# A change to a kernel

A Trainium2 kernel in Tile for eight cores. Each change is traced through the code before it is run; then its result is given, and at the end why.

## The inputs

From the reference program:

~~~python
kernel_name = 'mk_seq_postln_d1_jaxref_r8_bf8921'
_drawn_inputs = setup_float32
def setup_float32(seed: int=0):
    np.random.seed(seed)
    _w = jnp.asarray
    def _L0_attn_setup():
        import jax, jax.numpy as jnp
        import numpy as np
        DIM = 128
        HEADS = 16
        DIM_HEAD = 64
        key = jax.random.key(0)
        ks = jax.random.split(key, 6)
        inner = HEADS * DIM_HEAD
        s = lambda fan_in: 1.0 / np.sqrt(fan_in)
        return {'x': jax.random.normal(ks[0], (4, 512, DIM), dtype=jnp.float32), 'W_qkv': jax.random.normal(ks[1], (DIM, inner * 3), dtype=jnp.float32) * s(DIM), 'W_f': jax.random.normal(ks[2], (DIM_HEAD, DIM_HEAD), dtype=jnp.float32) * s(DIM_HEAD), 'b_f': jax.random.normal(ks[3], (DIM_HEAD,), dtype=jnp.float32) * 0.01, 'W_out': jax.random.normal(ks[4], (inner, DIM), dtype=jnp.float32) * s(inner), 'b_out': jax.random.normal(ks[5], (DIM,), dtype=jnp.float32) * 0.01}
    _L0_attn_in = _L0_attn_setup()
    def _L0_ffn_setup():
        import jax, jax.numpy as jnp
        import numpy as np
        NUM_EXPERTS = 8
        TOP_K = 2
        key = jax.random.key(0)
        ks = jax.random.split(key, 6)
        B, S, D, F = (2, 256, 128, 512)
        E = NUM_EXPERTS
        sd = 1.0 / np.sqrt(D)
        sf = 1.0 / np.sqrt(F)
        return {'x': jax.random.normal(ks[0], (B, S, D), dtype=jnp.float32), 'gate_w': jax.random.normal(ks[1], (E, D), dtype=jnp.float32) * sd, 'w1': jax.random.uniform(ks[2], (F, E, D), dtype=jnp.float32, minval=-sd, maxval=sd), 'b1': jax.random.uniform(ks[3], (E, F), dtype=jnp.float32, minval=-sd, maxval=sd), 'w2': jax.random.uniform(ks[4], (D, E, F), dtype=jnp.float32, minval=-sf, maxval=sf), 'b2': jax.random.uniform(ks[5], (E, D), dtype=jnp.float32, minval=-sf, maxval=sf)}
    _L0_ffn_in = _L0_ffn_setup()
    _d = {'L0_attn_x': _L0_attn_in['x'], 'L0_attn_W_qkv': _L0_attn_in['W_qkv'], 'L0_attn_W_f': _L0_attn_in['W_f'], 'L0_attn_b_f': _L0_attn_in['b_f'], 'L0_attn_W_out': _L0_attn_in['W_out'], 'L0_attn_b_out': _L0_attn_in['b_out'], 'L0_ffn_gate_w': _L0_ffn_in['gate_w'], 'L0_ffn_w1': _L0_ffn_in['w1'], 'L0_ffn_b1': _L0_ffn_in['b1'], 'L0_ffn_w2': _L0_ffn_in['w2'], 'L0_ffn_b2': _L0_ffn_in['b2']}
    _x0 = _d['L0_attn_x']
    _d['L0_attn_x'] = jax.random.normal(jax.random.fold_in(jax.random.key(0), 1), (8, 512, 128), dtype=_x0.dtype)
    del _x0
    return _d
def setup_float32(seed=0):
    import zlib
    import numpy as np
    out = dict(_drawn_inputs(seed))
    spreads = {}
    factors = {'L0_attn_b_f': 8.0, 'L0_attn_b_out': 4.464, 'L0_ffn_b1': 7.025, 'L0_ffn_b2': 4.959}
    for name, (base, spread) in spreads.items():
        noise = np.random.default_rng([zlib.crc32(name.encode()), seed]).standard_normal(out[name].shape)
        drawn = base * np.exp(spread * noise) if base else spread * noise
        out[name] = jnp.asarray(drawn.astype(out[name].dtype))
    for name, factor in factors.items():
        out[name] = (out[name] * factor).astype(out[name].dtype)
    return out
def setup_inputs():
    return {k: jnp.asarray(v).astype(jnp.bfloat16) for k, v in setup_float32(0).items()}
~~~

## The kernel

This version passes the check below.

~~~python
import concourse.bass as bass
from concourse import mybir
from concourse.masks import make_identity
from collections import deque
from contextlib import ExitStack
F32 = mybir.dt.float32
BF = mybir.dt.bfloat16
A = mybir.ActivationFunctionType
ALU = mybir.AluOpType
AX = mybir.AxisListType
def input_shard_spec():
    return {"L0_attn_x": (("core_a", "core_b", "hbm"), None, None)}
def kernel(tc, ins, outs):
    nc = tc.nc
    x = ins["L0_attn_x"]
    wqkv = ins["L0_attn_W_qkv"]
    wf = ins["L0_attn_W_f"]
    bfv = ins["L0_attn_b_f"]
    wo = ins["L0_attn_W_out"]
    bo = ins["L0_attn_b_out"]
    gw = ins["L0_ffn_gate_w"]
    w1 = ins["L0_ffn_w1"]
    b1 = ins["L0_ffn_b1"]
    w2 = ins["L0_ffn_w2"]
    b2 = ins["L0_ffn_b2"]
    out = outs[0]
    ET = mybir.EngineType
    with ExitStack() as st:
        cp = st.enter_context(tc.sbuf_pool(name="const", bufs=1))
        wk = st.enter_context(tc.sbuf_pool(name="work", bufs=3))
        sm = st.enter_context(tc.sbuf_pool(name="small", bufs=2))
        pp = st.enter_context(tc.psum_pool(name="pp", bufs=1))
        bankA = [pp.tile([128, 1024], F32, name=f"ba{i}") for i in range(2)]
        bankB = [pp.tile([128, 512], F32, name=f"bb{i}") for i in range(4)]
        ring = {"a": 0, "b": 0}
        def C(shape, dt, name):
            return cp.tile(shape, dt, name=name)
        def PA():
            ring["a"] += 1
            return bankA[(ring["a"] - 1) % 2]
        def PB():
            ring["b"] += 1
            return bankB[(ring["b"] - 1) % 4]
        def T16(p, n):
            return p[:].bitcast(BF)[:, 0:n * 128].rearrange("p (t c) -> p t c", t=n)
        xtm = C([128, 4, 128], BF, "xtm")
        xT = C([128, 4, 128], BF, "xT")
        xTn = C([128, 4, 128], BF, "xTn")
        wqkT = C([128, 16, 128], BF, "wqkT")
        wf2 = C([128, 64], BF, "wf2")
        w1n = C([128, 4, 8, 128], BF, "w1n")
        w1s = C([128, 8, 4, 128], BF, "w1s")
        wv = C([128, 1024], BF, "wv")
        wos = C([128, 8, 128], BF, "wos")
        w2T = C([128, 32, 128], BF, "w2T")
        w1T = C([128, 4096], BF, "w1T")
        brep = C([128, 128], BF, "brep")
        nb = C([128, 64], BF, "nb")
        bx = C([128, 2], F32, "bx")
        b512 = C([128, 1], F32, "b512")
        borep = C([128, 128], BF, "borep")
        b2p = C([128, 128], BF, "b2p")
        bgp = C([128, 128], BF, "bgp")
        bgs = C([128, 128], BF, "bgs")
        gwT = C([128, 8], BF, "gwT")
        cst = C([128, 128], BF, "cst")
        ones = C([128, 1], BF, "ones")
        ident = C([128, 128], BF, "ident")
        warm = C([128, 8], F32, "warm")
        wrm = C([128, 128], BF, "wrm")
        sel = C([128, 2], F32, "sel")
        mh = C([128, 4], F32, "mh")
        rec = C([128, 64], BF, "rec")
        kvT = C([128, 8, 128], BF, "kvT")
        x1m = C([128, 4, 129], BF, "x1m")
        gatep = C([128, 4, 128], BF, "gatep")
        wqf = C([128, 2048], BF, "wqf")
        kp = C([128, 4, 1024], BF, "kp")
        qp = C([128, 8, 512], BF, "qp")
        qs = C([128, 8, 512], BF, "qs")
        Kd = C([128, 8, 2], BF, "Kd")
        gt = C([128, 1024], BF, "gt")
        rn = C([128, 64], F32, "rn")
        M = C([128, 8, 128], BF, "M")
        x1T = C([128, 4, 128], BF, "x1T")
        acc = C([128, 4, 128], F32, "acc")
        accb = C([128, 4, 128], F32, "accb")
        gate = C([128, 4, 8], F32, "gate")
        of = C([128, 4, 128], BF, "of")
        every = [C([64, 8, 2, 128], BF, f"every{h}") for h in range(4)]
        ms = st.enter_context(ExitStack())
        ms.enter_context(tc.manual_schedule(engines={ET.PE, ET.Activation, ET.DVE, ET.Pool, ET.SP}))
        nc.sync.dma_start(out=wqkT[:, 8:16, :], in_=wqkv[:, 1024:2048], transpose=True)
        nc.scalar.dma_start(out=wf2[:], in_=wf[:, :].unsqueeze(0).broadcast_to([2, 64, 64]))
        nc.scalar.dma_start(out=xtm[:], in_=x[0].rearrange("(p t) c -> p t c", t=4))
        nc.vector.memset(warm[:], 0.0)
        nc.scalar.activation(warm[:], warm[:], A.Gelu_apprx_tanh)
        nc.vector.memset(wrm[:], 0.0)
        nc.vector.memset(cst[:], 1.0 / 128)
        nc.vector.memset(ones[:], 1.0)
        nc.vector.memset(bgp[:], 0.0)
        nc.vector.memset(bgs[:], 0.0)
        nc.vector.memset(b2p[:], 0.0)
        nc.gpsimd.dma_start(out=brep[:], in_=bfv[:].unsqueeze(0).unsqueeze(0).broadcast_to([128, 2, 64]))
        make_identity(nc, ident[:])
        nc.gpsimd.dma_start(out=bgp[0:32, :], in_=b1[:, :].rearrange("e (t f) -> (e t) f", f=128))
        nc.gpsimd.dma_start(out=bgp[32:40, :], in_=gw[:, :])
        nc.gpsimd.dma_start(out=borep[:], in_=bo[:].unsqueeze(0).broadcast_to([128, 128]))
        nc.gpsimd.dma_start(out=b2p[0:8, :], in_=b2[:, :])
        nc.sync.dma_start(out=wqkT[:, 0:8, :], in_=wqkv[:, 0:1024], transpose=True)
        w1r = w1[:, :, :].rearrange("(t p) e d -> p t e d", p=128)
        for h in range(2):
            nc.sync.dma_start(out=w1n[:, :, 4 * h:4 * h + 4, :], in_=w1r[:, :, 4 * h:4 * h + 4, :])
        nc.sync.dma_start(out=wv[:], in_=wqkv[:, 2048:3072])
        nc.sync.dma_start(out=wos[:], in_=wo[:, :].rearrange("(j p) c -> p j c", p=128))
        nc.vector.memset(sel[:], 0.0)
        nc.vector.memset(sel[0:64, 0:1], 1.0)
        nc.vector.memset(sel[64:128, 1:2], 1.0)
        nc.vector.memset(mh[:], -0.5)
        nc.vector.memset(kvT[:], 0.0)
        nc.vector.memset(x1m[:], 1.0)
        nc.vector.memset(gatep[:], 0.0)
        pw = bankB[3]
        for i in range(27):
            nc.tensor.matmul(pw[:, 0:128], wrm[:], wrm[:], start=True, stop=True)
        wqf4 = wqf[:].rearrange("p (g j r d) -> p g r j d", g=2, r=2, d=64)
        def fold(g, dst):
            for b in range(8):
                for r in range(2):
                    rs = slice(64 * r, 64 * r + 64)
                    nc.tensor.matmul(dst[r][:, b * 64:(b + 1) * 64], wqkT[rs, g * 8 + b, :], wf2[rs, :], start=True, stop=True)
        pfk = [bankB[0], bankB[1]]
        fold(1, pfk)
        pbc = bankB[3]
        nc.tensor.matmul(pbc[:, 0:1], brep[:], cst[:, 0:1], start=True, stop=True)
        nc.vector.tensor_scalar(nb[:], brep[:, 0:64], -1.0, None, ALU.mult)
        pxt = T16(bankB[2], 4)
        for t in range(4):
            nc.tensor.transpose(pxt[:, t], xtm[:, t], ident[:])
        pfk4 = [p[:].rearrange("p (j d) -> p j d", j=8) for p in pfk]
        nc.scalar.activation(wqf4[:, 1, 0, 0:4], pfk4[0][:, 0:4], A.Copy)
        nc.scalar.activation(wqf4[:, 1, 0, 4:8], pfk4[0][:, 4:8], A.Copy)
        nc.vector.tensor_copy(wqf4[:, 1, 1, 0:4], pfk4[1][:, 0:4])
        for t in range(4):
            nc.tensor.matmul(pbc[:, 1:2], xtm[:, t], ones[:], start=(t == 0), stop=(t == 3))
        nc.vector.tensor_copy(bx[:], pbc[:, 0:2])
        bcol, xcol = bx[:, 0:1], bx[:, 1:2]
        nc.vector.tensor_copy(xT[:], pxt)
        nc.vector.tensor_copy(wqf4[:, 1, 1, 4:8], pfk4[1][:, 4:8])
        for m in range(2):
            nc.gpsimd.tensor_copy(
                xTn[:, 2 * m:2 * m + 2].rearrange("p o (r q) -> p o r q", r=2),
                xT[:, 2 * m:2 * m + 2].rearrange("p r (q o) -> p o r q", o=2))
        xT2 = xTn[:].rearrange("p t n -> p (t n)")
        nc.gpsimd.tensor_copy(bgs[0:32, :], bgp[0:32, :])
        nc.gpsimd.tensor_tensor(bgs[32:40, 1:128], bgp[32:40, 0:127], bgp[32:40, 127:128].broadcast_to([8, 127]), ALU.subtract)
        for i in range(4):
            nc.tensor.matmul(bankA[1][:, 0:128], wrm[:], wrm[:], start=True, stop=True)
        pfq = bankA[0]
        fold(0, [pfq[:, 0:512], pfq[:, 512:1024]])
        pfq4 = pfq[:].rearrange("p (r j d) -> p r j d", r=2, d=64)
        for hj in range(2):
            nc.scalar.activation(wqf4[:, 0, :, 4 * hj:4 * hj + 4], pfq4[:, :, 4 * hj:4 * hj + 4], A.Copy)
        nb8 = nb[:].unsqueeze(1).broadcast_to([128, 8, 64])
        def ksum(g, t):
            for j in range(4 * g, 4 * g + 4):
                nc.tensor.matmul(pks[:, 4 * j + t:4 * j + t + 1], kp[:, t, j * 128:(j + 1) * 128], ones[:], start=True, stop=True)
        def GT(g, *ts):
            for t in ts:
                nc.tensor.matmul(pG[g][:, 0:512], xtm[:, t], kp[:, t, g * 512:(g + 1) * 512], start=(t == 0), stop=(t == 3))
        def gt_ev(g):
            nc.vector.scalar_tensor_tensor(
                gt[:, g * 512:(g + 1) * 512].rearrange("p (h d) -> p h d", h=8), brep[:, 0:64].unsqueeze(1).broadcast_to([128, 8, 64]), xcol,
                pG[g][:].rearrange("p (h d) -> p h d", h=8), ALU.mult, ALU.add)
        def kq_k(i, b):
            g, t = divmod(i, 4)
            pk = bankB[b]
            nc.tensor.matmul(pk[:], xT[:, t], wqf[:, 1024 + g * 512:1024 + (g + 1) * 512], start=True, stop=True)
            nc.vector.tensor_tensor(
                kp[:, t, g * 512:(g + 1) * 512].rearrange("p (h d) -> p h d", h=8),
                pk[:].rearrange("p (h d) -> p h d", h=8), nb8, ALU.max)
        def kq_q(i):
            pq = bankA[(i + 1) % 2]
            for j in (2 * i, 2 * i + 1):
                nc.tensor.matmul(pq[:, 512 * (j % 2):512 * (j % 2) + 512], wqf[:, j * 128:(j + 1) * 128], xT2, start=True, stop=True)
            nc.scalar.activation(qp[:, 2 * i:2 * i + 2].rearrange("p j n -> p (j n)"), pq[:], A.Relu, bias=bcol)
        def dummy(n):
            for i in range(n):
                nc.tensor.matmul(bankA[1][:, 0:128], wrm[:], wrm[:], start=True, stop=True)
        pG = [bankB[3], bankB[1]]
        kq_k(0, 0)
        kq_k(1, 2)
        kq_k(2, 1)
        kq_q(0)
        kq_k(3, 0)
        kq_q(1)
        pbg = T16(bankB[3], 1)[:, 0]
        nc.tensor.transpose(pbg, bgs[:], ident[:])
        nc.vector.tensor_copy(w1s[:, :, :, 0:1].rearrange("p e t o -> p (e t o)"), pbg[:, 0:32])
        nc.vector.tensor_copy(gwT[:], pbg[:, 32:40])
        kq_k(4, 2)
        kq_k(5, 1)
        kq_q(2)
        GT(0, 0, 1)
        kq_k(6, 0)
        GT(0, 2)
        kq_k(7, 2)
        GT(0, 3)
        gt_ev(0)
        kq_q(3)
        pks = bankB[0][:, 0:32]
        for t in range(4):
            ksum(0, t)
        GT(1, 0, 1)
        for t in range(4):
            ksum(1, t)
        GT(1, 2, 3)
        w2f = w2[:, :, :].rearrange("d e f -> d (e f)")
        for q in range(4):
            e0_, e1_ = 2 * q, 2 * q + 2
            nc.gpsimd.tensor_tensor(
                w1s[:, e0_:e1_, :, 1:128].rearrange("p e t d -> p t e d"),
                w1n[:, :, e0_:e1_, 0:127],
                w1n[:, :, e0_:e1_, 127:128].broadcast_to([128, 4, 2, 127]),
                ALU.subtract,
            )
            nc.sync.dma_start(
                out=w1T[:, q * 1024:(q + 1) * 1024].rearrange("p (b f) -> p b f", f=128),
                in_=w1s[:, e0_:e1_].rearrange("p e t d -> p (e t d)"),
                transpose=True,
            )
            if q < 2:
                nc.sync.dma_start(out=w2T[:, q * 16:(q + 1) * 16, :], in_=w2f[:, q * 2048:(q + 1) * 2048], transpose=True)
        nc.vector.tensor_scalar(b512[:], bcol, 512.0, None, ALU.mult)
        ks1 = C([128, 8], F32, "ks1")
        nc.vector.reduce_sum(ks1[:], pks.rearrange("p (j t) -> p j t", t=4), axis=AX.X)
        nc.vector.scalar_tensor_tensor(
            Kd[:], ks1[:].unsqueeze(2).broadcast_to([128, 8, 2]), b512[:, 0:1],
            sel[:].unsqueeze(1).broadcast_to([128, 8, 2]), ALU.add, ALU.mult)
        ring["b"] = 2
        pkv = {}
        def kv_mm(g):
            pkv[g] = PB()
            for j in range(4):
                jj = 4 * g + j
                nc.tensor.matmul(pkv[g][:, j * 128:(j + 1) * 128], wv[:, jj * 128:(jj + 1) * 128], gt[:, jj * 128:(jj + 1) * 128], start=True, stop=True)
        def kv_ev(g):
            p3 = pkv[g][:].rearrange("p (j d) -> p j d", j=4)
            sl = slice(4 * g, 4 * g + 4)
            nc.scalar.activation(kvT[0:64, sl, 0:64], p3[0:64, :, 0:64], A.Copy)
            if g == 0:
                nc.scalar.activation(kvT[64:128, sl, 64:128], p3[64:128, :, 64:128], A.Copy)
            else:
                nc.vector.tensor_copy(kvT[64:128, sl, 64:128], p3[64:128, :, 64:128])
        Mf = M[:].rearrange("p j c -> p (j c)")
        def M_mm(g):
            p = bankA[g]
            for j in range(4):
                jj = 4 * g + j
                nc.tensor.matmul(p[:, j * 128:(j + 1) * 128], kvT[:, jj], wos[:, jj], start=True, stop=True)
            nc.scalar.activation(Mf[:, g * 512:(g + 1) * 512], p[:, 0:512], A.Copy)
        def norm(ts):
            n0, n1 = 16 * ts[0], 16 * ts[-1] + 16
            pn = PB()
            for t in ts:
                for j in range(8):
                    c = 16 * t - n0 + 2 * j
                    nc.tensor.matmul(pn[:, c:c + 2], qp[:, j, t * 128:(t + 1) * 128], Kd[:, j], start=True, stop=True)
            def ev():
                nc.vector.tensor_scalar_add(rn[:, n0:n1], pn[:, 0:n1 - n0], 1e-6)
                with nc.allow_low_precision(reason="bf16 matmul operand"):
                    nc.vector.reciprocal(rec[:, n0:n1], rn[:, n0:n1])
            return ev
        pf = [None] * 4
        def bcast(t):
            p = T16(PB(), 8)
            for j in range(8):
                for r in range(2):
                    c = t * 16 + 2 * j + r
                    nc.tensor.transpose(p[64 * r:64 * r + 64, j], rec[:, c:c + 1].broadcast_to([128, 64]), ident[:])
            tok = slice(t * 128, (t + 1) * 128)
            return lambda: nc.vector.tensor_tensor(qs[:, :, tok], qp[:, :, t * 128:(t + 1) * 128], p, ALU.mult)
        def final(t):
            p = PA() if t < 2 else PB()
            o = p[:, 0:128]
            pf[t] = o
            nc.tensor.matmul(o, xT2[:, t * 128:(t + 1) * 128], ident[:], start=True, stop=False)
            nc.tensor.matmul(o, cst[:], borep[:], start=False, stop=False)
            for j in range(8):
                nc.tensor.matmul(o, qs[:, j, t * 128:(t + 1) * 128], M[:, j], start=False, stop=(j == 7))
        mvs = {}
        def bn(key, src):
            bst = sm.tile([128, 6], F32, name="bst")
            nc.vector.bn_stats(bst[:], src)
            mvs[key] = bst
        def agg(key):
            agg1(key)
            agg2(key)
        def agg1(key):
            bst = mvs.pop(key)
            mvs[key] = mv = sm.tile([128, 2], F32, name="mv")
            nc.vector.bn_aggr(mv[:], bst[:])
        def agg2(key):
            mv = mvs.pop(key)
            rstd = sm.tile([128, 1], F32, name="rstd")
            ve = sm.tile([128, 1], F32, name="ve")
            nc.vector.tensor_scalar_add(ve[:], mv[:, 1:2], 1e-5)
            nc.gpsimd.tensor_tensor(rstd[:], ve[:], mh[:, 0:1], ALU.pow)
            mvs[key] = (mv, rstd)
        def stats(key, src):
            bn(key, src)
            agg(key)
        def apply1(t):
            mv, rstd = mvs.pop(("a", t))
            nc.vector.tensor_scalar(x1m[:, t, 1:129], pf[t], mv[:, 0:1], rstd[:, 0:1], ALU.subtract, ALU.mult)
        pts = {}
        def trP(t):
            pts[t] = pt = T16(PB(), 1)[:, 0]
            nc.tensor.transpose(pt, x1m[:, t, 0:128], ident[:])
        def trC(t):
            nc.vector.tensor_copy(x1T[:, t], pts.pop(t))
        def tr(t):
            trP(t)
            trC(t)
        kv_mm(0)
        kv_ev(0)
        n0 = norm([0])
        gt_ev(1)
        n0()
        n1 = norm([1, 2, 3])
        kv_mm(1)
        kv_ev(1)
        n1()
        m0 = bcast(0)
        M_mm(0)
        M_mm(1)
        m0()
        bcast(1)()
        ring["a"] = 0
        final(0)
        bn(("a", 0), pf[0])
        m2 = bcast(2)
        final(1)
        agg(("a", 0))
        m2()
        m3 = bcast(3)
        apply1(0)
        bn(("a", 1), pf[1])
        trP(0)
        agg1(("a", 1))
        trC(0)
        agg2(("a", 1))
        final(2)
        m3()
        rt = {}
        def logits(hf):
            rt[hf] = pl = PB()
            for tt in range(2):
                nc.tensor.matmul(pl[:, tt * 8:(tt + 1) * 8], x1T[:, 2 * hf + tt], gwT[:], start=True, stop=True)
        def router(hf):
            ts = slice(2 * hf, 2 * hf + 2)
            S = [128, 2, 8]
            mx, z, mk, th, den, dr, ex = (sm.tile(S, F32, name=n) for n in ("mx", "z", "mk", "th", "den", "dr", "ex"))
            sme = sm.tile([128, 2], F32, name="sme")
            smr = sm.tile([128, 2], F32, name="smr")
            pl3 = rt[hf][:, 0:16].rearrange("p (t e) -> p t e", t=2)
            def s0():
                for tt in range(2):
                    nc.vector.max(mx[:, tt], pl3[:, tt])
            def s1():
                nc.vector.tensor_tensor(z[:], pl3, mx[:, :, 0:1].broadcast_to(S), ALU.subtract)
                nc.vector.tensor_tensor(mk[:], pl3, mx[:, :, 1:2].broadcast_to(S), ALU.is_ge)
                nc.scalar.activation(th[:], z[:], A.Tanh, scale=0.5)
            def s2():
                nc.vector.tensor_scalar(den[:], th[:], -1.0, 1.0, ALU.mult, ALU.add)
            def s3():
                nc.vector.reciprocal(dr[:], den[:])
            def s4():
                nc.vector.scalar_tensor_tensor(ex[:], th[:], 1.0, dr[:], ALU.add, ALU.mult)
            def s5():
                nc.vector.reduce_sum(sme[:], ex[:], axis=AX.X)
            def s6():
                nc.vector.reciprocal(smr[:], sme[:])
            def s7():
                for tt in range(2):
                    nc.vector.scalar_tensor_tensor(gate[:, 2 * hf + tt], ex[:, tt], smr[:, tt:tt + 1], mk[:, tt], ALU.mult, ALU.mult)
                nc.gpsimd.tensor_copy(gatep[:, ts, 0:8], gate[:, ts])
            return [s0, s1, s2, s3, s4, s5, s6, s7]
        gTs = C([128, 4, 128], BF, "gTs")
        b2s = {}
        pgts = {}
        def b2T(hf):
            pgts[hf] = pgt = T16(PB(), 2)
            for tt in range(2):
                nc.tensor.transpose(pgt[:, tt], gatep[:, 2 * hf + tt], ident[:])
        def b2C(hf):
            nc.vector.tensor_copy(gTs[:, 2 * hf:2 * hf + 2], pgts.pop(hf))
        def b2M(*ts):
            p = PB()
            for i, t in enumerate(ts):
                nc.tensor.matmul(p[:, 128 * i:128 * i + 128], gTs[:, t], b2p[:], start=True, stop=True)
            nc.scalar.activation(accb[:, ts[0]:ts[-1] + 1].rearrange("p t c -> p (t c)"), p[:, 0:128 * len(ts)], A.Copy)
        outv = out[:, :, :].rearrange("b (q o m r) c -> q b m o (r c)", o=2, m=2, r=2)
        hs_, hTs, ys = {}, {}, {}
        def H(s):
            t, ep = divmod(s, 4)
            p = PA()
            for r in range(2):
                for ft in range(4):
                    i = (2 * ep + r) * 4 + ft
                    nc.tensor.matmul(p[:, (r * 4 + ft) * 128:(r * 4 + ft + 1) * 128], w1T[:, i * 128:(i + 1) * 128], x1T[:, t], start=True, stop=True)
            hs_[s] = p
        def G(s):
            hT = wk.tile([128, 8, 128], BF, name="hT")
            nc.scalar.activation(hT[:].rearrange("p f n -> p (f n)"), hs_.pop(s)[:], A.Gelu_apprx_tanh)
            hTs[s] = hT
        def Y(s):
            t, ep = divmod(s, 4)
            hT = hTs.pop(s)
            y = PB()
            ys[s] = [y[:, 0:128], y[:, 128:256] if s < 15 else PB()[:, 0:128]]
            for r in range(2):
                for ft in range(4):
                    nc.tensor.matmul(ys[s][r], hT[:, r * 4 + ft, :], w2T[:, (2 * ep + r) * 4 + ft, :], start=(ft == 0), stop=(ft == 3))
        fill = deque()
        def filler():
            for _ in range(2 if len(fill) > 4 else 1):
                if fill:
                    fill.popleft()()
        first_b = {0: 6, 1: 1, 2: 5, 3: 1}
        def AC(s):
            t, ep = divmod(s, 4)
            y = ys.pop(s)
            for r in range(2):
                e = 2 * ep + r
                in1 = a_ = acc[:, t]
                if e == 0:
                    in1 = x1m[:, t, 1:129]
                elif e == first_b[t] or (e > first_b[t] and e % 2 and t > 0):
                    in1 = a_ = accb[:, t]
                nc.vector.scalar_tensor_tensor(a_, y[r], gate[:, t, e:e + 1], in1, ALU.mult, ALU.add)
                filler()
        def merge(eng, t):
            eng.tensor_tensor(acc[:, t], acc[:, t], accb[:, t], ALU.add)
        def ln2_steps(t):
            key = ("b", t)
            st_ = {}
            def ag():
                bst = mvs[key]
                st_["mv"] = mv = sm.tile([128, 2], F32, name="mv")
                nc.vector.bn_aggr(mv[:], bst[:])
            def pw_():
                mv = st_["mv"]
                rstd = sm.tile([128, 1], F32, name="rstd")
                ve = sm.tile([128, 1], F32, name="ve")
                (nc.vector if t == 3 else nc.gpsimd).tensor_scalar(ve[:], mv[:, 1:2], 1e-5, None, ALU.add)
                nc.gpsimd.tensor_tensor(rstd[:], ve[:], mh[:, 0:1], ALU.pow)
                mvs[key] = (mv, rstd)
            def ap():
                LN2(t)
                send(t)
            if t < 3:
                none = lambda: None
                return [lambda: merge(nc.gpsimd, t), none] + [none] * 2 * (t == 2) + [lambda: bn(key, acc[:, t]), ag, pw_, none, none, none, ap]
            return [lambda: merge(nc.vector, t), lambda: bn(key, acc[:, t]), ag, pw_, ap]
        def LN2(t):
            mv, rstd = mvs.pop(("b", t))
            eng = nc.gpsimd if t == 2 else nc.vector
            eng.tensor_scalar(of[:, t], acc[:, t], mv[:, 0:1], rstd[:, 0:1], ALU.subtract, ALU.mult)
        H(0)
        G(0)
        final(3)
        apply1(1)
        trP(1)
        bn(("a", 2), pf[2])
        trC(1)
        agg(("a", 2))
        H(1)
        G(1)
        bn(("a", 3), pf[3])
        agg(("a", 3))
        ring["b"] = 2
        logits(0)
        r0 = router(0)
        r0[0]()
        r0[1]()
        apply1(2)
        apply1(3)
        for f in r0[2:]:
            f()
        ring["b"] = 1
        H(2)
        G(2)
        Y(0)
        H(3)
        G(3)
        Y(1)
        AC(0)
        H(4)
        G(4)
        Y(2)
        AC(1)
        b2T(0)
        b2C(0)
        H(5)
        G(5)
        Y(3)
        b2M(0, 1)
        AC(2)
        trP(2)
        fill.append(lambda: trC(2))
        AC(3)
        cc = st.enter_context(tc.collective(replica_groups=[list(range(8))], shared_outs=[ev[:] for ev in every], sems=4))
        def send(t):
            inc = 0
            for r in range(2):
                inc += cc.remote_dma_broadcast_einops(every[t][:, :, r], of[64 * r:64 * r + 64, t], remote_sem=cc.sems[t], repeat="R p f -> S p R f")
            if t == 2:
                held.append(inc)
                return
            if t == 3:
                nc.scalar.activation(warm[:, 0:1], of[:, 3, 0:1], A.Copy)
                fetch(2, held[0], nc.scalar)
            fetch(t, inc, nc.sync)
        held = []
        def fetch(t, inc, eng):
            cc.wait_inc(cc.sems[t], inc, acquire=[every[t][:]])
            eng.dma_start(out=outv[:, :, t // 2, t % 2], in_=every[t][:].rearrange("q b r c -> q b (r c)"))
        for s in range(4, 16):
            if s + 2 < 16:
                H(s + 2)
                G(s + 2)
            if s == 9:
                b2T(1)
                b2C(1)
            Y(s)
            if s == 5:
                logits(1)
                fill.extend(router(1))
            if s == 10:
                b2M(2)
            if s == 11:
                b2M(3)
            if s == 4:
                trP(3)
                fill.append(lambda: trC(3))
            if s == 15:
                while fill:
                    fill.popleft()()
            AC(s)
            if s == 5:
                fill.extend(ln2_steps(0))
            if s in (7, 11):
                fill.extend(ln2_steps(s // 4))
        for f in ln2_steps(3):
            f()
~~~

## The check

Each version is built for the chip and then run in the instruction-level simulator with its race detector on. The run must end, and the outputs must be finite and agree with the reference within bounds. A version can fail by a data race, a semaphore race, a deadlock, NaN or inf, wrong values, a read of memory that it has not written, or a refusal by the build. The simulator fills memory that was never written with NaN and refuses most reads of bytes that still belong to an earlier tile. Tile gives a tile its slot at its first write; tiles of one tag take their slots in the order in which the code first writes them, while other ready work may be reordered; a deadlock over slots is found when the kernel is built. The race detector takes semaphore waits and drains, with what follows from them, as order. Queue order serves between TensorE's matmuls and transposes, except in the row-tile case below; on another engine it does not order a compute instruction's write after an earlier compute instruction's read, whatever the distance. It also counts as data races, when nothing orders them, two engines on one PSUM bank and 32-partition quadrant, reads included; two matmuls from different row tiles of one tiling mode into one bank and quadrant; and two Pool instructions in which different Q7 cores both read or both write the same 16 partitions, the cores being counted from each operand's start partition. A wait on an engine's compute instruction covers its earlier compute instructions. Most reads of SBUF or PSUM bytes last written under another tensor's name are refused, padding included.

## Change 1, to the kernel above

~~~diff
--- before.py
+++ after.py
@@ -84,7 +84,7 @@
         M = C([128, 8, 128], BF, "M")
         x1T = C([128, 4, 128], BF, "x1T")
         acc = C([128, 4, 128], F32, "acc")
-        accb = C([128, 4, 128], F32, "accb")
+        accb = C([128, 5, 128], F32, "accb")
         gate = C([128, 4, 8], F32, "gate")
         of = C([128, 4, 128], BF, "of")
         every = [C([64, 8, 2, 128], BF, f"every{h}") for h in range(4)]
@@ -248,10 +248,7 @@
             p3 = pkv[g][:].rearrange("p (j d) -> p j d", j=4)
             sl = slice(4 * g, 4 * g + 4)
             nc.scalar.activation(kvT[0:64, sl, 0:64], p3[0:64, :, 0:64], A.Copy)
-            if g == 0:
-                nc.scalar.activation(kvT[64:128, sl, 64:128], p3[64:128, :, 64:128], A.Copy)
-            else:
-                nc.vector.tensor_copy(kvT[64:128, sl, 64:128], p3[64:128, :, 64:128])
+            nc.scalar.activation(kvT[64:128, sl, 64:128], p3[64:128, :, 64:128], A.Copy)
         Mf = M[:].rearrange("p j c -> p (j c)")
         def M_mm(g):
             p = bankA[g]
@@ -350,7 +347,6 @@
         agg1(("a", 1))
         trC(0)
         agg2(("a", 1))
-        final(2)
         m3()
         rt = {}
         def logits(hf):
@@ -399,7 +395,7 @@
             p = PB()
             for i, t in enumerate(ts):
                 nc.tensor.matmul(p[:, 128 * i:128 * i + 128], gTs[:, t], b2p[:], start=True, stop=True)
-            nc.scalar.activation(accb[:, ts[0]:ts[-1] + 1].rearrange("p t c -> p (t c)"), p[:, 0:128 * len(ts)], A.Copy)
+            nc.scalar.activation(accb[:, ts[0] + 1:ts[-1] + 2].rearrange("p t c -> p (t c)"), p[:, 0:128 * len(ts)], A.Copy)
         outv = out[:, :, :].rearrange("b (q o m r) c -> q b m o (r c)", o=2, m=2, r=2)
         hs_, hTs, ys = {}, {}, {}
         def H(s):
@@ -427,21 +423,25 @@
             for _ in range(2 if len(fill) > 4 else 1):
                 if fill:
                     fill.popleft()()
-        first_b = {0: 6, 1: 1, 2: 5, 3: 1}
+        first_b = {0: 1, 1: 1, 2: 5, 3: 1}
+        def ab(t):
+            return accb[:, t + (t > 0)]
         def AC(s):
             t, ep = divmod(s, 4)
             y = ys.pop(s)
             for r in range(2):
                 e = 2 * ep + r
-                in1 = a_ = acc[:, t]
-                if e == 0:
-                    in1 = x1m[:, t, 1:129]
-                elif e == first_b[t] or (e > first_b[t] and e % 2 and t > 0):
-                    in1 = a_ = accb[:, t]
-                nc.vector.scalar_tensor_tensor(a_, y[r], gate[:, t, e:e + 1], in1, ALU.mult, ALU.add)
+                if e == 1 and t == 0:
+                    nc.vector.tensor_scalar(ab(0), y[r], gate[:, t, e:e + 1], None, ALU.mult)
+                else:
+                    a_ = ab(t) if e % 2 and e >= first_b[t] else acc[:, t]
+                    in1 = x1m[:, t, 1:129] if e == 0 else a_
+                    nc.vector.scalar_tensor_tensor(a_, y[r], gate[:, t, e:e + 1], in1, ALU.mult, ALU.add)
                 filler()
         def merge(eng, t):
-            eng.tensor_tensor(acc[:, t], acc[:, t], accb[:, t], ALU.add)
+            if t == 0:
+                eng.tensor_tensor(ab(0), ab(0), accb[:, 1], ALU.add)
+            eng.tensor_tensor(acc[:, t], acc[:, t], ab(t), ALU.add)
         def ln2_steps(t):
             key = ("b", t)
             st_ = {}
@@ -469,46 +469,49 @@
             eng.tensor_scalar(of[:, t], acc[:, t], mv[:, 0:1], rstd[:, 0:1], ALU.subtract, ALU.mult)
         H(0)
         G(0)
-        final(3)
+        final(2)
         apply1(1)
         trP(1)
+        final(3)
+        trC(1)
         bn(("a", 2), pf[2])
-        trC(1)
-        agg(("a", 2))
+        ring["b"] = 2
+        logits(0)
         H(1)
         G(1)
-        bn(("a", 3), pf[3])
-        agg(("a", 3))
-        ring["b"] = 2
-        logits(0)
         r0 = router(0)
         r0[0]()
         r0[1]()
-        apply1(2)
-        apply1(3)
-        for f in r0[2:]:
+        agg1(("a", 2))
+        bn(("a", 3), pf[3])
+        agg2(("a", 2))
+        r0[2]()
+        agg1(("a", 3))
+        r0[3]()
+        agg2(("a", 3))
+        for f in r0[4:]:
             f()
-        ring["b"] = 1
+        bankB[:] = [bankB[0], bankB[2], bankB[3], bankB[1]]
+        ring["b"] = 0
         H(2)
         G(2)
         Y(0)
+        apply1(2)
         H(3)
         G(3)
         Y(1)
+        fill.append(lambda: apply1(3))
         AC(0)
         H(4)
         G(4)
         Y(2)
         AC(1)
-        b2T(0)
-        b2C(0)
         H(5)
         G(5)
+        b2T(0)
         Y(3)
-        b2M(0, 1)
         AC(2)
-        trP(2)
-        fill.append(lambda: trC(2))
+        b2C(0)
         AC(3)
         cc = st.enter_context(tc.collective(replica_groups=[list(range(8))], shared_outs=[ev[:] for ev in every], sems=4))
         def send(t):
@@ -530,25 +533,27 @@
             if s + 2 < 16:
                 H(s + 2)
                 G(s + 2)
+            if s == 4:
+                b2M(0, 1)
             if s == 9:
                 b2T(1)
                 b2C(1)
             Y(s)
-            if s == 5:
+            if s in (4, 5):
+                trP(s - 2)
+                fill.append(lambda t=s - 2: trC(t))
+            if s == 6:
                 logits(1)
-                fill.extend(router(1))
+                fill.extendleft(reversed(router(1)))
             if s == 10:
                 b2M(2)
             if s == 11:
                 b2M(3)
-            if s == 4:
-                trP(3)
-                fill.append(lambda: trC(3))
             if s == 15:
                 while fill:
                     fill.popleft()()
             AC(s)
-            if s == 5:
+            if s == 4:
                 fill.extend(ln2_steps(0))
             if s in (7, 11):
                 fill.extend(ln2_steps(s // 4))
~~~

### Trace

1. Diff in order.
 - `accb` grows from [128,4,128] to [128,5,128], 512 B more per partition.
 - `kv_ev` moves the g=1 lower-half copy from DVE to ACT; it reads bankB[1] and writes kvT.
 - `final(2)` leaves its place before `m3()`.
 - `b2M` writes accb at index t+1.
 - `first_b[0]` becomes 1; `ab(t)` is new; `AC` and `merge` change for t=0.
 - The section after `H(0)` reorders `final(2)`, `final(3)`, `logits(0)`, the layer-norm statistics and `apply1(2)`, `apply1(3)`; `bankB` is permuted to [B0,B2,B3,B1] and the ring set to 0.
 - `b2T(0)`, `b2C(0)`, `b2M(0, 1)` and `trP(2)` move later.
 - In the s loop: `trP(s - 2)` at s=4 and s=5 with a queued `trC`; `logits(1)` and `router(1)` at s=6, the router at the left of `fill`; `ln2_steps(0)` queued after AC(4).

2. accb indices. `b2M(0, 1)` writes `accb[:, 1:3]`, `b2M(2)` index 3, `b2M(3)` index 4. `ab(0)` is index 0, `ab(1)` 2, `ab(2)` 3, `ab(3)` 4. Is index 0 written before it is read? At t=0, e=1, `nc.vector.tensor_scalar(ab(0), y[r], gate[:, t, e:e + 1], None, ALU.mult)` writes it; e=3, 5 and 7 then add to it. `merge` at t=0 adds `accb[:, 1]`, the bias, and then adds the sum to acc. For t=1, e=1 at s=4 needs index 2, written by `b2M(0, 1)` earlier in that trip. For t=2, e=5 at s=10 needs index 3, written by `b2M(2)` at s=10 before AC. For t=3, index 4 is written at s=11. The arithmetic holds, and the operands (PSUM input with an SBUF scalar on DVE, SBUF only on Pool) are legal: the Trainium skill's PSUM page allows VectorE to read PSUM, and `merge` on Pool touches SBUF alone.

3. `kv_ev(1)` on ACT: a PSUM read and an SBUF write at partitions 64 to 128, the same form as the g=0 copy. Both ACT reads of bankB[1] follow `kv_mm(1)` by dependency, and M_mm(1) follows the kvT writes. It also removes a second reading engine from that bank.

4. Banks up to the permutation, with `ring["b"]` starting at 2: kv_mm(0) B2, norm B3, norm B0, kv_mm(1) B1, bcast(0) B2, bcast(1) B3, bcast(2) B0, bcast(3) B1, trP(0) B2. `final(2)` then takes B3, trP(1) B0, and `final(3)` B1, whose bcast(3) data `m3()` has already read. The ring is set to 2, so `logits(0)` takes B2, read out by trC(0). Each accumulation group of `final` is alone in its bank, so no `first_mm` clears another group. H(1) takes bankA[1] after `apply1(1)` has read pf[1].

5. After the permutation: Y(0) B0, Y(1) B2, Y(2) B3, b2T(0) B1, Y(3) B0. Is pf[2] in B3 read before Y(2)? `apply1(2)` precedes H(3). Is pf[3] in B1 read before b2T(0)? It is queued in `fill`, and the first `filler()` of AC(0) pops it. Then s=4: b2M B2, Y(4) B3, trP(2) B1, after `b2C(0)` has read B1. s=5: Y(5) B0, trP(3) B2. No live bank is overwritten here.

6. Tiles of pool `sm`, two slots per tag. mv2 takes mv0's slot after `apply1(0)`; mv3 takes mv1's after `apply1(1)`. The next mv comes in `ln2_steps(0)`, executed at s=5, after `apply1(2)` and `apply1(3)`. rstd and ve follow the same order. No slot cycle.

7. Does x1T hold all of its columns when the logits need them? `logits(0)` reads x1T[:,0] and x1T[:,1]; trC(0) and trC(1) precede it in the code. `logits(1)` reads `x1T[:, 2 * hf + tt]`, that is x1T[:,2] and x1T[:,3], so trC(2) and trC(3) must have been issued by then. The queue has to be counted.
 - After AC(0), `fill` is empty: apply1(3) was its only entry.
 - s=4: `fill.append(lambda t=s - 2: trC(t))` queues trC(2). AC(4) at r=0 pops it; r=1 finds nothing. Then `if s == 4: fill.extend(ln2_steps(0))`: for t=0 the list is merge, none, bn, ag, pw_, none, none, none, ap, nine entries.
 - s=5: trP(3) is issued and trC(3) is appended on the right, as entry ten.
 - AC(5), r=0: `2 if len(fill) > 4 else 1` gives 2, popping merge and none. r=1: length 8, again 2, popping bn and ag. Six remain: pw_, none, none, none, ap, trC(3).
 - s=6: H(8), G(8), Y(6), then `logits(1)`. trC(3) is still in the queue.

8. Can anything else have written x1T[:,3]? The only writer in the printed code is `nc.vector.tensor_copy(x1T[:, t], pts.pop(t))` in `trC`, with no memset of x1T. x1T lives in the bufs=1 `const` pool under its own name. So the matmul for tt=1 of `logits(1)` takes as stationary operand 128 columns that no traced instruction has written. Dependency tracking follows the traced order: the later trC(3) becomes a write after this read and cannot be placed in front of it, and PE and DVE are under `manual_schedule`. The order is fixed on every schedule, so this is not a race.

9. Does the deferral last? After `logits(1)`, `fill.extendleft(reversed(router(1)))` puts eight router steps in front, pushing trC(3) further back: fourteen entries, four popped in AC(6). Router step s0 would take the max over logits of unwritten data, and s7 would put the result into gate[:,3]. H(12) at s=10 reads x1T[:,3] only after trC(3) is popped, so the logits are the one early reader.

10. Is there an earlier failure? Steps 2 to 6 show none before s=6. The permutation only rebinds list entries; `extendleft` on a deque is valid Python; accb's growth is small. The remaining places (b2T(1) at s=9, the sends) lie after the fault.

11. Forecast: the first fault, certain on every schedule, is `logits(1)` reading x1T[:,3], with trC(3) queued behind nine layer-norm steps of which AC(5) executes only four. It should be met as a read of never-written memory. Those bytes hold the simulator's NaN fill, so the symptom may also be named as NaN in the second half's logits; the cause is the unwritten read.

Verdict before the run: it reads memory that it has not written, or goes out of bounds (chance of passing: 3 in 100).

### Result

The version read memory that it had not written, or went out of bounds.

~~~text
concourse.bass_interp.WorkerFailure: Worker process crashed during simulation: 1 (exit code 1), 2 (exit code 1), 3 (exit code 1), 4 (exit code 1), 5 (exit code 1), 6 (exit code 1), 7 (exit code 1), 8 (exit code 1)
Worker 1 raised RuntimeError: Attempt to read data for sbuf tensor x1T_151 (id: 45) accessed memory that's uninitialized
(The other workers' errors are in this exception's `raised`, and on stderr.)
~~~

## Trying a fix

Steps 7 and 8 found it: the uninitialized tensor `x1T_151` is `x1T`, whose slice 3 `logits(1)` reads while `trC(3)` waits behind `ln2_steps(0)`. The repair has to run `trC(3)` by AC(5); queueing it at the left does so and keeps the deferral.

~~~diff
--- before.py
+++ after.py
@@ -542,5 +542,5 @@
             if s in (4, 5):
                 trP(s - 2)
-                fill.append(lambda t=s - 2: trC(t))
+                fill.appendleft(lambda t=s - 2: trC(t))
             if s == 6:
                 logits(1)
~~~

AC(5) first meets ten entries and pops `trC(3)` and the merge, then a blank and `bn`, so `x1T` is complete before `logits(1)`. Six layer-norm entries stay; with the router in front, AC(6) and AC(7) finish its eight steps before AC(8) needs `gate[:, 2]`. The bank sequence is unchanged and each bank is read before reuse. What remains is a fault hidden after s=6, in the sends or slots, but the recount finds none. Chance of passing: 90 in 100.

The patched version passed the check.

The run confirms that with `trC(3)` popped first in AC(5) the check passes; it was not run on a chip. The patch cures the fault and keeps the change's deferral, giving up one queue place, so `ag` misses AC(5) and, behind the router's eight steps, which take AC(6) and AC(7), is popped in AC(8). "has to run `trC(3)` by AC(5)" is too strict: it must be issued before `logits(1)`, so a direct call at s=6 in front of that would also serve.

## Why change 1 failed

The rule comes from the message: a matmul's read of SBUF bytes that were never written is refused. The kernel before the change also queued this copy by `fill.append`, but into an empty queue at s=4. AC(4) popped it, `logits(1)` came at s=5, and the layer-norm steps joined only after AC(5).

A chip would be harmed (not run). By the code's order the matmul would use whatever the column held, and `router(1)` would put the result into `gate[:, 3]`, which is not computed again, so tile 3 would be mixed with wrong gates.

The trace in hindsight. The forecast was right. Step 7 decided it by counting the queue, and step 8 by ruling out any other writer of `x1T[:, 3]`.

Step 9's fourteen entries and its claim that H(12) comes after the pop hold: `trC(3)` leaves the queue in AC(9), and H(12) is issued at s=10.

Step 11 left open whether the symptom would be named as NaN; the result settles that it is the unwritten read. The bank and slot checks of steps 4 to 6 are supported by the patched version's pass, which keeps those lines.

To carry over. When a change queues more work in a shared first-in queue, or moves a consumer outside it, count the entries ahead of each queued producer and the pops before the consumer is issued: here `trC(3)` needed to leave `fill` before `logits(1)`.
